# Attention denominators: reciprocals taken with heads on partitions and spread over features by split-precision matmuls, with new constants built on GpSimd

A Trainium2 kernel in raw Bass, reviewed for correctness before it was run.

## The reference

~~~python
import numpy as np
import jax
import jax.numpy as jnp
def _softmax(x, axis=-1):
    return jax.nn.softmax(x, axis=axis)
def _gelu(x):
    return jax.nn.gelu(x, approximate=True)
def _silu(x):
    return jax.nn.silu(x)
def _sigmoid(x):
    return jax.nn.sigmoid(x)
def _layernorm(x, axis=-1, eps=1e-05):
    m = jnp.mean(x, axis=axis, keepdims=True)
    v = jnp.var(x, axis=axis, keepdims=True)
    return (x - m) / jnp.sqrt(v + eps)
def _scatter_add(tgt, idx, src, axis=0):
    return tgt.at[idx].add(src)
def _segment_sum(src, seg, n):
    return jax.ops.segment_sum(src, seg, n)
kernel_name = 'mk_seq_preln_d1_jaxref_r4_aad26a'
def setup_inputs(seed: int=0):
    np.random.seed(seed)
    _w = jnp.asarray
    def _L0_attn_setup():
        import jax, jax.numpy as jnp
        import numpy as np
        N_HEADS = 16
        CHUNK = 128
        def _phi(x):
            return jax.nn.elu(x) + 1.0
        key = jax.random.key(seed)
        ks = jax.random.split(key, 5)
        d = 256
        scale = (2.0 / (d + d)) ** 0.5
        W = lambda k: jax.random.normal(k, (d, d), jnp.float32) * scale
        return {'x': jax.random.normal(ks[0], (4, 1024, d), jnp.float32), 'Wq': W(ks[1]), 'bq': jnp.zeros((d,), jnp.float32), 'Wk': W(ks[2]), 'bk': jnp.zeros((d,), jnp.float32), 'Wv': W(ks[3]), 'bv': jnp.zeros((d,), jnp.float32), 'Wo': W(ks[4]), 'bo': jnp.zeros((d,), jnp.float32)}
    _L0_attn_in = _L0_attn_setup()
    def _L0_ffn_setup():
        import jax, jax.numpy as jnp
        import numpy as np
        B, S, H, F, G = (8, 512, 256, 1024, 128)
        EPS = 1e-05
        def _dequant(q, scales, g):
            K, N = q.shape
            w = (q.astype(jnp.float32) - 128.0).reshape(K // g, g, N) * scales[:, None, :]
            return w.reshape(K, N)
        key = jax.random.key(seed)
        ks = jax.random.split(key, 8)
        x = jax.random.normal(ks[0], (B, S, H), dtype=jnp.float32)
        ln_gamma = jnp.ones((H,), jnp.float32)
        ln_beta = jnp.zeros((H,), jnp.float32)
        fc1_q = jax.random.randint(ks[1], (H, F), 0, 64, dtype=jnp.int32)
        fc2_q = jax.random.randint(ks[2], (F, H), 0, 64, dtype=jnp.int32)
        fc1_scales = jax.random.uniform(ks[3], (H // G, F), jnp.float32) * 0.02 + 0.001
        fc2_scales = jax.random.uniform(ks[4], (F // G, H), jnp.float32) * 0.02 + 0.001
        fc1_bias = jax.random.normal(ks[5], (F,), jnp.float32) * 0.02
        fc2_bias = jax.random.normal(ks[6], (H,), jnp.float32) * 0.02
        return {'x': x, 'ln_gamma': ln_gamma, 'ln_beta': ln_beta, 'fc1_q': fc1_q, 'fc1_scales': fc1_scales, 'fc1_bias': fc1_bias, 'fc2_q': fc2_q, 'fc2_scales': fc2_scales, 'fc2_bias': fc2_bias}
    _L0_ffn_in = _L0_ffn_setup()
    _d = {'L0_attn_x': _L0_attn_in['x'], 'L0_attn_Wq': _L0_attn_in['Wq'], 'L0_attn_bq': _L0_attn_in['bq'], 'L0_attn_Wk': _L0_attn_in['Wk'], 'L0_attn_bk': _L0_attn_in['bk'], 'L0_attn_Wv': _L0_attn_in['Wv'], 'L0_attn_bv': _L0_attn_in['bv'], 'L0_attn_Wo': _L0_attn_in['Wo'], 'L0_attn_bo': _L0_attn_in['bo'], 'L0_ffn_ln_gamma': _L0_ffn_in['ln_gamma'], 'L0_ffn_ln_beta': _L0_ffn_in['ln_beta'], 'L0_ffn_fc1_q': _L0_ffn_in['fc1_q'], 'L0_ffn_fc1_scales': _L0_ffn_in['fc1_scales'], 'L0_ffn_fc1_bias': _L0_ffn_in['fc1_bias'], 'L0_ffn_fc2_q': _L0_ffn_in['fc2_q'], 'L0_ffn_fc2_scales': _L0_ffn_in['fc2_scales'], 'L0_ffn_fc2_bias': _L0_ffn_in['fc2_bias']}
    _x0 = _d['L0_attn_x']
    _d['L0_attn_x'] = jax.random.normal(jax.random.fold_in(jax.random.key(seed), 1), (32, 512, 256), dtype=_x0.dtype)
    del _x0
    return _d
def reference(L0_attn_x, L0_attn_Wq, L0_attn_bq, L0_attn_Wk, L0_attn_bk, L0_attn_Wv, L0_attn_bv, L0_attn_Wo, L0_attn_bo, L0_ffn_ln_gamma, L0_ffn_ln_beta, L0_ffn_fc1_q, L0_ffn_fc1_scales, L0_ffn_fc1_bias, L0_ffn_fc2_q, L0_ffn_fc2_scales, L0_ffn_fc2_bias):
    def _L0_attn_ref(x, Wq, bq, Wk, bk, Wv, bv, Wo, bo):
        import jax, jax.numpy as jnp
        import numpy as np
        N_HEADS = 16
        CHUNK = 128
        def _phi(x):
            return jax.nn.elu(x) + 1.0
        b, s, dm = x.shape
        h = N_HEADS
        d = dm // h
        def proj(W, bias):
            y = x @ W.T + bias
            return y.reshape(b, s, h, d).transpose(0, 2, 1, 3).reshape(b * h, s, d)
        q = _phi(proj(Wq, bq))
        k = _phi(proj(Wk, bk))
        v = proj(Wv, bv)
        C = CHUNK
        n = s // C
        to_chunks = lambda t: t.reshape(b * h, n, C, d).transpose(1, 0, 2, 3)
        qc, kc, vc = (to_chunks(q), to_chunks(k), to_chunks(v))
        mask = jnp.tril(jnp.ones((C, C), bool))
        def step(carry, inp):
            S, z = carry
            qi, ki, vi = inp
            scores = jnp.einsum('bqd,bkd->bqk', qi, ki)
            scores = jnp.where(mask, scores, jnp.zeros((), scores.dtype))
            num = jnp.einsum('bqk,bkd->bqd', scores, vi) + jnp.einsum('bqd,bde->bqe', qi, S)
            kcum = jnp.cumsum(ki, axis=1) + z[:, None, :]
            den = jnp.sum(qi * kcum, axis=-1, keepdims=True)
            out = num / den
            S2 = S + jnp.einsum('bkd,bke->bde', ki, vi)
            z2 = z + ki.sum(axis=1)
            return ((S2, z2), out)
        init = (jnp.zeros((b * h, d, d), x.dtype), jnp.zeros((b * h, d), x.dtype))
        _, outs = jax.lax.scan(step, init, (qc, kc, vc))
        out = outs.transpose(1, 0, 2, 3).reshape(b, h, s, d).transpose(0, 2, 1, 3).reshape(b, s, dm)
        return out @ Wo.T + bo
    def _L0_ffn_ref(x, ln_gamma, ln_beta, fc1_q, fc1_scales, fc1_bias, fc2_q, fc2_scales, fc2_bias):
        import jax, jax.numpy as jnp
        import numpy as np
        B, S, H, F, G = (8, 512, 256, 1024, 128)
        EPS = 1e-05
        def _dequant(q, scales, g):
            K, N = q.shape
            w = (q.astype(jnp.float32) - 128.0).reshape(K // g, g, N) * scales[:, None, :]
            return w.reshape(K, N)
        residual = x
        mu = jnp.mean(x, axis=-1, keepdims=True)
        var = jnp.mean(jnp.square(x - mu), axis=-1, keepdims=True)
        h = (x - mu) * jax.lax.rsqrt(var + EPS) * ln_gamma + ln_beta
        hf = h.reshape(-1, H)
        w1 = _dequant(fc1_q, fc1_scales, G)
        y = hf @ w1 + fc1_bias
        y = jax.nn.silu(y)
        w2 = _dequant(fc2_q, fc2_scales, G)
        z = y @ w2 + fc2_bias
        return residual + 0.5 * z.reshape(residual.shape)
    x = L0_attn_x
    x = x + _L0_attn_ref(_layernorm(x, axis=-1), L0_attn_Wq, L0_attn_bq, L0_attn_Wk, L0_attn_bk, L0_attn_Wv, L0_attn_bv, L0_attn_Wo, L0_attn_bo)
    x = x + _L0_ffn_ref(_layernorm(x, axis=-1), L0_ffn_ln_gamma, L0_ffn_ln_beta, L0_ffn_fc1_q, L0_ffn_fc1_scales, L0_ffn_fc1_bias, L0_ffn_fc2_q, L0_ffn_fc2_scales, L0_ffn_fc2_bias)
    return x
_drawn_inputs = setup_inputs
def setup_inputs(seed=0):
    import zlib
    import numpy as np
    out = dict(_drawn_inputs(seed))
    spreads = {'L0_attn_bq': (0.0, 0.8),
     'L0_attn_bk': (0.0, 0.8),
     'L0_attn_bv': (0.0, 0.1),
     'L0_attn_bo': (0.0, 0.1),
     'L0_ffn_ln_gamma': (1.0, 0.2),
     'L0_ffn_ln_beta': (0.0, 0.1)}
    factors = {'L0_attn_Wq': 7.211, 'L0_attn_Wk': 3.922, 'L0_ffn_fc1_bias': 8.0, 'L0_ffn_fc2_bias': 8.0}
    for name, (base, spread) in spreads.items():
        noise = np.random.default_rng([zlib.crc32(name.encode()), seed]).standard_normal(out[name].shape)
        drawn = base * np.exp(spread * noise) if base else spread * noise
        out[name] = jnp.asarray(drawn.astype(out[name].dtype))
    for name, factor in factors.items():
        out[name] = (out[name] * factor).astype(out[name].dtype)
    return out
~~~

## The kernel before

This version passed the check below.

Parts that the change does not touch are left out, as marked.

~~~python
from contextlib import ExitStack
import concourse.bass as bass
from concourse import mybir
import numpy as np
F32 = mybir.dt.float32
F32R = mybir.dt.float32r
I32 = mybir.dt.int32
ALU = mybir.AluOpType
ACT = mybir.ActivationFunctionType
P = 128
EPS = 1e-5
class Event:
    def __init__(self, sem, per, step=1, early=0):
        self.sem, self.per, self.step, self.early = sem, per, step, early
    def done(self, instruction):
        return instruction.then_inc(self.sem, self.step)
    def value(self, batch, k):
        return (batch + self.early) * (self.per * self.step) + (k + 1) * self.step
class Waiter:
    def __init__(self, engine, i):
        self.engine, self.i, self.known = engine, i, {}
    def alone(self, event, shift=0, k=None):
        self.need(event, shift, k)
        self.engine.sem_inc(self.idle, 1)
    def need(self, event, shift=0, k=None):
# ... lines 26 to 30 left out
        if not isinstance(value, int) or value > 0:
            self.engine.wait_ge(event.sem, value)
def build(nc, x, wq_t, bq, wk_t, bk, wv_t, bv, wo_t, bo, gamma, beta, q1, sc1, b1, q2, sc2, b2, out):
    B, S, D = x.shape
    F = q1.shape[1]
    HEADS = 16
    HD = D // HEADS
    C = S // P
    T = D // P
    HT = HEADS // T
    FT = F // P
    HALF = P // 2
    U = C * T
    PAIRS = HT // 2
    ROWS = 6 * HD
    HV = HT // 2
    G1, G2 = sc1.shape[0], sc2.shape[0]
    SLOTS = 4
    WARM, WARM_BETWEEN = 22, 5
    assert D == 2 * P and S == 4 * P and HD == 16 and G1 == T and G2 == FT
    x_v = x.rearrange("b (c p) d -> b p c d", p=P)
    out_v = out.rearrange("b (c p) d -> b p c d", p=P)
    with ExitStack() as ctx:
        def sb(name, shape, dtype=F32):
            return ctx.enter_context(nc.sbuf_tensor(name, shape, dtype))
        def bank(name):
            return ctx.enter_context(nc.psum_tensor(name, [P, 512], F32))
        def sem(name):
            return ctx.enter_context(nc.semaphore(name))
        w_hi = {n: sb(f"w{n}_hi", [P, T, D], F32R) for n in "qkvo"}
        w_lo = {n: sb(f"w{n}_lo", [P, T, D], F32R) for n in "qkvo"}
        w1_q = sb("w1_q", [P, T, F], F32R)
        w2_hi, w2_lo = sb("w2_hi", [P, FT, D], F32R), sb("w2_lo", [P, FT, D], F32R)
        ident = sb("ident", [P, P])
        head_ones = sb("head_ones", [P, P])
        causal = sb("causal", [P, P])
        head_one = sb("head_one", [P, 32])
        ones = sb("ones", [P, 1])
        table_warm = sb("table_warm", [P, 1])
        minus_half = sb("minus_half", [P, 2, C])
        bias_qk = sb("bias_qk", [P, 2, T])
        bias_qkm = sb("bias_qkm", [P, 2, T])
        bias_qk1 = sb("bias_qk1", [P, 2, T])
        scale_1 = sb("scale_1", [P, T, FT])
        bias_1 = sb("bias_1", [P, FT])
        beta_w1 = sb("beta_w1", [P, T, FT])
        bias_1in = sb("bias_1in", [P, FT])
        gamma_c, beta_c, bv_c = sb("gamma_c", [P, T]), sb("beta_c", [P, T]), sb("bv_c", [P, T])
        bias_o = sb("bias_o", [P, D])
        bias_2 = sb("bias_2", [P, D])
        x_in = sb("x_in", [P, C, D])
        xb = sb("xb", [P, C, D])
        x_hat = sb("x_hat", [P, C, D])
        xt_hi, xt_lo = sb("xt_hi", [P, T, S], F32R), sb("xt_lo", [P, T, S], F32R)
        clip = sb("clip", [P, 2, S])
        phi_q, phi_k = sb("phi_q", [P, T, S]), sb("phi_k", [P, T, S])
        qk = sb("qk", [P, T, S])
        rden_tok = sb("rden_tok", [P, T, C, HT])
        k_stack, q_stack = sb("k_stack", [ROWS, T, PAIRS, S], F32R), sb("q_stack", [ROWS, T, PAIRS, 2, S], F32R)
        k_tok = sb("k_tok", [P, C, D])
        v_pad = sb("v_pad", [P, C, HT * T // 2, 4, HD])
        probs = [sb(f"probs{n}", [P, HT, P]) for n in range(2)]
        den_rows = sb("den_rows", [P, 2 * P])
        gt_hi, gt_lo = sb("gt_hi", [P, T, S], F32R), sb("gt_lo", [P, T, S], F32R)
        x1 = sb("x1", [P, C, D])
        hn2 = x_hat
        res = sb("res", [P, C, D])
        silu_f = sb("silu_f", [P, SLOTS, S])
        k_hi, k_lo = (silu_f[:, n * T:(n + 1) * T, :] for n in range(2))
        q_hi, q_lo = (tile_[:, :, :].rearrange("p h q -> p (h q)").rearrange("p (t s) -> p t s", t=T) for tile_ in probs)
        s_hi, s_lo = sb("s_hi", [P, FT, S], F32R), sb("s_lo", [P, FT, S], F32R)
        stats1, stats2 = sb("stats1", [P, C, 6]), sb("stats2", [P, C, 6])
# ... lines 103 to 115 left out
        k_rows, q_rows = (nc.dram_tensor(f"{n}_rows", [T, 2, P, S], F32, kind="Internal").ap() for n in "kq")
        num = [bank(f"num{t}") for t in range(T)]
        state_acc = bank("state_acc")
        sc = [bank(f"sc{r}") for r in range(2)]
        ring = [bank(f"ring{n}") for n in range(3)]
        RING = {"ht0": 2, "v1": 1, "kt1": 0, "f1a": 0, "f1b": 1, "f2a": 2, "f2b": 0, "f3a": 0, "f3b": 2, "f4a": 2, "f4b": 0, "rb0": 2,
                "f5a": 0, "f5b": 1, "f6a": 2, "f6b": 0, "rb1": 1, "f7a": 2, "f7b": 0, "xt0": 1, "xt1": 2, "k0": 1, "q0": 0, "z0": 0,
                "wo0": 2, "z1": 1}
        USES = list(RING)
        NEXT_USES = {"xt0", "xt1", "k0", "q0"}
        BORROWED = {"v0": state_acc, "kt0": state_acc, "ht1": num[0], "f0a": num[0], "f0b": num[1], "wo1": num[0]}
        FFN_USES = {"ht0", "ht1", "z0", "z1"} | {f"f{j}{ab}" for j in range(FT) for ab in "ab"}
        SCORES = {(0, 0): 0, (0, 1): 1, (1, 0): 0, (1, 1): 1, (2, 0): 0, (2, 1): 1, (3, 0): 0, (3, 1): 2,
                  (4, 0): 0, (4, 1): 2, (5, 0): 1, (5, 1): 2, (6, 0): 0, (6, 1): 1, (7, 0): 2, (7, 1): 0}
        STEPS = list(SCORES)
# ... lines 131 to 135 left out
        def qk_bank(is_q, m):
            return sc[is_q] if m else ring_bank("kq"[is_q] + "0")
        def by_head(ap):
            return flat(ap).rearrange("p (h q) -> p h q", h=HT)
        SCORE_TILES = (*(tile_[:, :, :] for tile_ in probs), by_head(phi_k[:, :, :]), by_head(clip[:, :, :]))
        SCORE_TILE = (0, 1, 0, 1, 0, 2, 1, 3)
        IN_PHI_K, IN_CLIP = (max(u for u in range(U) if SCORE_TILE[u] == n) for n in (2, 3))
        def masked_scores(u):
            return SCORE_TILES[SCORE_TILE[u]]
        def tile_before(u):
            earlier = [v for v in range(u) if SCORE_TILE[v] == SCORE_TILE[u]]
            return earlier[-1] if earlier else None
        state = k_tok[:, :, :].rearrange("p c (a x) -> p (c a) x", a=2)
        def state_sums(t):
            return state_acc[:, t * (C - 1) * 32:(t + 1) * (C - 1) * 32]
        def den_tok(t):
            return num[1][:, 2 * P:4 * P].rearrange("p (x g h) -> p g x h", x=2, h=32)[:, 2 * t:2 * t + 2, :, 0:HT]
        TAIL = ((num[1], num[0]), (state_acc, ring[0]), (ring[1], ring[2]))
        def ffn_bank(j, t, A):
            return ring_bank(f"f{j}{'ab'[t]}") if A else TAIL[j % 3][t]
        def z_bank(n, A):
            return ring_bank(f"z{n}") if A else sc[n]
        def ring_bank(use):
            return BORROWED[use] if use in BORROWED else ring[RING[use]]
        def ev(name, per, **more):
            return Event(sem(name), per, **more)
        load = ev("load", 1, step=16)
        ln1_st = ev("ln1_st", 1)
# ... lines 164 to 173 left out
        e_kh, e_kl, e_qh, e_ql = ev("e_kh", T), ev("e_kl", T), ev("e_qh", T), ev("e_ql", T)
        k_out, q_out = ([ev(f"{n}_out{t}", 1, step=16 * 2) for t in range(T)] for n in "kq")
        k_in = [ev(f"k_in{t}", 1, step=16 * 3) for t in range(T)]
        q_in = [ev(f"q_in{t}", 1, step=16 * 6) for t in range(T)]
        sc_pe = ev("sc_pe", U)
        masked = [ev(f"masked{r}", U) for r in range(2)]
        upd_pe, snap = ev("upd_pe", 1), ev("snap", T)
        num_pe = ev("num_pe", T)
        av_pe = ev("av_pe", U)
        den_pe, den_sb, den_tr, rden, rspread, rb_pe, rb_sb = ev("den_pe", 1), ev("den_sb", 1), ev("den_tr", 1), ev("rden", 1), ev("rspread", 1), ev("rb_pe", T), ev("rb_sb", T)
        attn, at_h, at_l = ev("attn", T), ev("at_h", T), ev("at_l", T)
        wo_pe, e_x1 = ev("wo_pe", C // 2), ev("e_x1", C // 2)
        ln2_st, ln2_mv, ln2_ve, ln2_r = ev("ln2_st", 1), ev("ln2_mv", 1), ev("ln2_ve", 1), ev("ln2_r", 1)
        res_c, ln2_b = ev("res_c", 1), ev("ln2_b", 1)
        x_again = ev("x_again", 1, step=16)
        e_hn2 = ev("e_hn2", C)
        F_ = dict(early=1)
        res_m, e_res = ev("res_m", 1, **F_), ev("e_res", 1, **F_)
        ht_pe, ht_h, ht_l = ev("ht_pe", T, **F_), ev("ht_h", T, **F_), ev("ht_l", T, **F_)
        f_pe = ev("f_pe", T * FT, **F_)
        f_a, f_b = ev("f_a", FT, **F_), ev("f_b", FT, **F_)
        silu, sh, sl = ev("silu", FT, **F_), ev("sh", FT, **F_), ev("sl", FT, **F_)
        z_pe, e_out = ev("z_pe", C // 2, **F_), ev("e_out", C // 2, **F_)
        store = ev("store", 2, step=16, **F_)
        Waiter.idle = sem("idle")
        p_const, p_bias, p_dma = sem("p_const"), sem("p_bias"), sem("p_dma")
        p_zero, p_late, p_xhat = sem("p_zero"), sem("p_late"), sem("p_xhat")
        p_wdma = {n: sem(f"p_wdma_{n}") for n in ("k", "q", "v", "o", "1", "2")}
        p_split_a, p_split_v, p_v, p_pe = sem("p_split_a"), sem("p_split_v"), sem("p_v"), sem("p_pe")
        LAST_READ = {
            "ht0": (ht_l, 0), "v1": (v_sb, 3), "kt1": (kt_sb, 1), "rb0": (rb_sb, 0),
            "rb1": (rb_sb, 1), "z0": (e_out, 0), "z1": (e_out, 1), "wo0": (e_x1, 0),
            "xt0": (xt_l, 0), "xt1": (xt_l, 1), "k0": (phi, 0), "q0": (phi, 1),
        } | {f"f{j}{ab}": ((f_a, f_b)["ab".index(ab)], j) for j in range(FT) for ab in "ab"}
        def batch_shift(use):
# ... lines 209 to 273 left out
        def pe_iteration(e, i, A, Fn, N, N2, preparation=None, bias_products=None):
# ... lines 275 to 382 left out
            def update_states():
                w.need(kt_sb, 0, 1)
                w.need(v_sb, 0, C - 2)
                for t in range(T):
                    for c in range(C - 1):
                        later = C - 1 - c
                        for pair in range(HT // 2):
                            rows = slice(32 * pair, 32 * pair + 32)
                            last = e.matmul(
                                state_sums(t)[rows, 32 * c:32 * (C - 1)].rearrange("p (n a x) -> p n a x", n=later, a=2),
                                k_tok[:, c, t * P + 32 * pair:t * P + 32 * pair + 32],
                                v_pad[:, c, t * HT // 2 + pair, 0:4:3, :][:, None, :, :].to_broadcast([P, later, 2, HD]),
                                start=(c == 0), stop=True, skip_group_check=True)
                upd_pe.done(last)
            def values(u):
                t, c = divmod(u, C)
                for r in range(2):
                    w.need(masked[r], 0, u)
                w.need(v_sb, 0, c)
                if c == 0 and Fn:
                    w.need(f_b, -1, 0)
                if u == C:
                    w.need(rden, 0)
                for odd in range(2):
                    for pair in range(HT // 2):
                        last = e.matmul(
                            num[t][32 * pair:32 * pair + 32, c * P:(c + 1) * P],
                            v_pad[:, c, t * HT // 2 + pair, 2 * odd:2 * odd + 2, :],
                            masked_scores(u)[:, 2 * pair + odd, :],
                            start=(c == 0 and odd == 0), stop=(odd == 1), skip_group_check=True)
                av_pe.done(last)
            def denominators():
                w.need(qkcum, 0)
                if Fn:
                    w.need(f_b, -1, 0)
                else:
                    w.need(attn, -1, 1)
                for t in range(T):
                    for half in range(2):
                        g = 2 * t + half
                        last = e.matmul(num[1][32 * g:32 * g + 32, 0:2 * P], head_one[:, :],
                                        qk[:, t, 2 * P * half:2 * P * (half + 1)], start=True, stop=True,
                                        skip_group_check=True)
                den_pe.done(last)
            def denominators_back():
                w.need(den_sb, 0)
                for x in range(2):
                    last = e.transpose(num[1][:, (2 + x) * P:(3 + x) * P], den_rows[:, x * P:(x + 1) * P], ident[:, :])
                den_tr.done(last)
            def spread_reciprocals(t):
                w.need(rspread, 0)
                free_bank(w, f"rb{t}", present)
                for c in range(C):
                    last = e.transpose(ring_bank(f"rb{t}")[:, c * P:(c + 1) * P],
                                       qk[:, t, c * P:(c + 1) * P], ident[:, :])
                rb_pe.done(last)
            def project_kq(m):
                if N:
                    pe_projection(e, w, "k", m, 1, present)
                    pe_projection(e, w, "q", m, 1, present)
            def project_v(n):
                if A:
                    w.need(xt_l)
                    pe_tokens(e, w, "v", (xt_hi, xt_lo), f"v{n}", present, v_pe)
            def output_projection():
                w.need(at_l)
                for n in range(2):
                    pe_tokens(e, w, "o", (gt_hi, gt_lo), f"wo{n}", present, wo_pe)
            if not A and N:
                first_transposes()
                for n in range(WARM_BETWEEN):
                    e.matmul(num[1][:, 0:P], ident[:, :], ident[:, :], start=True, stop=True)
                preparation()
                project_kq(0)
                project_kq(1)
                bias_products()
                return
            if not A:
                ffn_in()
                fc2(3, -2)
# ... lines 463 to 469 left out
            project_v(0)
            if Fn:
                ffn_in()
            project_v(1)
# ... lines 474 to 476 left out
            fc1(0)
            fc1(1)
            scores(1)
            fc1(2)
            update_states()
            values(0)
            denominators()
            scores(2)
            fc1(3)
            denominators_back()
            scores(3)
            values(1)
            values(2)
            from_state(1)
            fc1(4)
            scores(4)
            from_state(2)
            spread_reciprocals(0)
            values(3)
# ... lines 496 to 559 left out
        def ve_iteration(e, i, A, Fn, N, N2, preparation=(None, None, None)):
# ... lines 561 to 586 left out
            def ffn_scaled(j):
# ... lines 588 to 592 left out
                f_a.done(e.tensor_scalar(silu_f[:, j % SLOTS, :], ffn_bank(j, 0, A)[:, :], scale_1[:, 0, j:j + 1],
                                         bias_1[:, j:j + 1], ALU.mult, ALU.add))
            def ffn_sum(j):
                if not Fn:
                    return
                if not A and 0 < j < FT - 1:
                    ffn_scaled(j + 1)
                w.need(f_a, -1, j)
                w.need(f_pe, -1, T * j + 1)
                slot = silu_f[:, j % SLOTS, :]
                f_b.done(e.scalar_tensor_tensor(out=slot, in0=ffn_bank(j, 1, A)[:, :], scalar=scale_1[:, 1, j:j + 1],
                                                in1=slot, op0=ALU.mult, op1=ALU.add))
                if not A and j == 0:
                    ffn_scaled(1)
            def mask(u):
# ... lines 608 to 612 left out
            def snapshots(t):
                w.need(upd_pe, 0)
                ns = slice(t * (C - 1), (t + 1) * (C - 1))
                snap.done(e.tensor_tensor(
                    state[:, ns, :].rearrange("p n (g x) -> p n g x", x=32),
                    state_sums(t).rearrange("p (n x) -> p n x", x=32)[:, :, None, :].to_broadcast([P, C - 1, HT // 2, 32]),
                    head_ones[:, :].rearrange("p (g x) -> p g x", x=32)[:, None, :, :].to_broadcast([P, C - 1, HT // 2, 32]),
                    ALU.mult))
            def reciprocals():
                w.need(den_tr, 0)
                for t in range(T):
                    last = e.reciprocal(rden_tok[:, t, :, :].rearrange("p (a x) h -> p a x h", a=2), den_tok(t))
                rden.done(last)
            def attention(t):
                w.need(rb_sb, 0, t)
                w.need(num_pe, 0, t)
                attn.done(e.tensor_tensor(qk[:, t, :], num[t][:, :], qk[:, t, :], ALU.mult))
            def final(n, shift=-1, bank_=None):
                w.need(z_pe, shift, n)
                w.need(e_res, shift)
                w.need(store, shift - 1)
                if A and not N:
                    w.need(av_pe, 0, IN_CLIP)
                cs = slice(2 * n, 2 * n + 2)
                e_out.done(e.scalar_tensor_tensor(
                    out=clip[:, n, :], in0=(bank_ or z_bank(n, A))[:, :], scalar=0.5,
                    in1=res[:, cs, :].rearrange("p c d -> p (c d)"), op0=ALU.mult, op1=ALU.add))
            def residual():
                w.need(res_c, -1)
                w.need(e_out, -2)
                for c in range(C):
                    last = e.tensor_scalar(res[:, c, :], x1[:, c, :], res_mul[:, c:c + 1], res_add[:, c:c + 1],
                                           ALU.mult, ALU.add)
                res_m.done(last)
            def ffn_input_lo():
                for t in range(T):
                    w.need(ht_h, -1, t)
                    ht_l.done(e.scalar_tensor_tensor(
                        out=gt_lo[:, t, :], in0=ring_bank(f"ht{t}")[:, :], scalar=gamma_c[:, t:t + 1],
                        in1=gt_hi[:, t, :].bitcast(F32), op0=ALU.mult, op1=ALU.subtract))
            def input_norm():
                if Fn:
# ... lines 655 to 781 left out
        def ac_iteration(e, i, A, Fn, N, N2, preparation=None):
# ... lines 783 to 813 left out
            def exponentials(t, s):
                for n in (2 * t, 2 * t + 1):
# ... lines 816 to 826 left out
                    w.need(qk_clip, s, n)
                    qk_exp.done(e.activation(part, part, ACT.Exp, scale=-1.0))
            def values_out(n):
                for c in (2 * n, 2 * n + 1):
# ... lines 831 to 834 left out
                    v_sb.done(e.activation(
                        v_pad[:, c, :, 0:4:3, :],
                        ring_bank(f"v{n}")[:, h * D:(h + 1) * D].rearrange("p (r a x) -> p r a x", a=2, x=HD),
                        ACT.Copy))
            def ffn_norm():
                w.need(ln2_b, -1)
                for c in range(C):
                    e_hn2.done(e.activation(hn2[:, c, :], x1[:, c, :], ACT.Identity, bias=hn2_add[:, c:c + 1],
                                            scale=ln2_rstd[:, 1, c:c + 1]))
            def ffn_input_hi():
                for t in range(T):
                    w.need(wo_pe, -1)
                    w.need(ht_pe, -1, t)
                    ht_h.done(e.activation(gt_hi[:, t, :], ring_bank(f"ht{t}")[:, :], ACT.Copy,
                                           scale=gamma_c[:, t:t + 1]))
            def keys_out(n):
                w.need(kt_pe, 0, n)
                w.need(num_pe, -1)
                kt_sb.done(e.activation(k_tok[:, 2 * n:2 * n + 2, :],
                                        ring_bank(f"kt{n}")[:, :].rearrange("p (c d) -> p c d", c=2), ACT.Copy))
            def denominators_out():
                w.need(den_pe, 0)
                den_sb.done(e.activation(den_rows[:, :], num[1][:, 0:2 * P], ACT.Copy))
            def reciprocals_spread():
                w.need(rden, 0)
                rspread.done(e.activation(qk[:, :, :].rearrange("p t (c h x) -> p (t c h) x", c=C, x=HD),
                                          rden_tok[:, :, :, :].rearrange("p t c h -> p (t c h)")[:, :, None]
                                          .to_broadcast([P, U * HT, HD]), ACT.Copy))
            def reciprocals_out(t):
                w.need(rb_pe, 0, t)
                rb_sb.done(e.activation(qk[:, t, :], ring_bank(f"rb{t}")[:, :], ACT.Copy))
            def input_hi():
                for t in range(T):
                    w.need(v_pe, 0)
                    transposed_hi(f"xt{t}", t, xt_pe, xt_hi, 1, xt_h)
            def attention_hi(t):
                w.need(attn, 0, t)
                w.need(f_pe, -1)
                at_h.done(e.activation(gt_hi[:, t, :], qk[:, t, :], ACT.Copy))
            if Fn:
                e.activation(table_warm[:, 0:1], ones[:, 0:1], ACT.Silu)
                ffn_norm()
                ffn_input_hi()
            if A:
                values_out(0)
                values_out(1)
                keys_out(0)
                keys_out(1)
            ffn_scaled(0)
            ffn_scaled(1)
            ffn_silu(0)
            ffn_scaled(2)
            ffn_silu(1)
            if A:
                denominators_out()
            ffn_scaled(3)
            ffn_silu(2)
            if A:
                reciprocals_spread()
            ffn_scaled(4)
            ffn_silu(3)
            if A:
                reciprocals_out(0)
            ffn_scaled(5)
            ffn_silu(4)
            ffn_scaled(6)
            ffn_silu(5)
            if A:
# ... lines 903 to 926 left out
            ln1_r.done(e.tensor_tensor(rstd1[:, :], ve1[:, :], minus_half[:, 0, :], ALU.pow))
        def po_iteration(e, i, A, Fn, N, N2):
            w = Waiter(e, i)
            def ffn_lo(j):
                if not Fn:
                    return
                w.need(sh, -1, j)
                w.need(z_pe, -2)
                sl.done(e.tensor_tensor(s_lo[:, j, :], silu_f[:, j % SLOTS, :], s_hi[:, j, :].bitcast(F32), ALU.subtract))
            ffn_lo(0)
            ffn_lo(1)
            for j in range(2, FT):
                if A and j == FT - 2:
                    w.need(x_again, 0)
                    e_xb.done(e.tensor_tensor(xb[:, :, :], xb[:, :, :], bias_o[:, None, :].to_broadcast([P, C, D]), ALU.add))
                ffn_lo(j)
                if Fn and not A and j in (4, 5):
                    w.need(res_m, -1)
                    for c in (2 * j - 8, 2 * j - 7):
                        last = e.tensor_tensor(res[:, c, :], res[:, c, :], bias_2[:, :], ALU.add)
                    if j == 5:
                        e_res.done(last)
            if Fn and A:
                w.need(res_m, -1)
                e_res.done(e.tensor_tensor(res[:, :, :], res[:, :, :], bias_2[:, None, :].to_broadcast([P, C, D]), ALU.add))
            if N:
                for t in range(T):
                    w.need(kcum, 1, t)
                    w.need(phi, 1, 2 * t + 1)
                    qkcum.done(e.tensor_tensor(qk[:, t, :], qk[:, t, :], phi_q[:, t, :], ALU.mult))
            if A:
                w.need(ln2_ve, 0)
# ... lines 959 to 969 left out
        def sp_stack(e, w, t, s):
            w.need(e_kl, s, t)
            for n, part in enumerate((k_hi, k_lo)):
                e.dma_start(k_rows[t, n], part[:, t, :]).then_inc(k_out[t].sem, 16)
            w.need(e_ql, s, t)
            for n, part in enumerate((q_hi, q_lo)):
                e.dma_start(q_rows[t, n], part[:, t, :]).then_inc(q_out[t].sem, 16)
            w.need(k_out[t], s)
            for n, part in enumerate((0, 1, 0)):
                e.dma_start(k_stack[2 * HD * n:2 * HD * (n + 1), t, :, :].bitcast(F32),
                            k_rows[t, part].rearrange("(g r) n -> r g n", g=PAIRS)).then_inc(k_in[t].sem, 16)
            w.need(q_out[t], s)
            for n, part in enumerate((0, 0, 1)):
                for odd in range(2):
                    first = HD * (2 * n + odd)
                    e.dma_start(q_stack[first:first + HD, t, :, odd, :].bitcast(F32),
                                q_rows[t, part].rearrange("(g a r) n -> a r g n", g=PAIRS, a=2)[odd])\
                        .then_inc(q_in[t].sem, 16)
        def sp_iteration(e, i, A, Fn, N, N2, preparation=None):
            w = Waiter(e, i)
            def sp_store(n):
# ... lines 991 to 995 left out
            if N:
                for t in range(T):
                    sp_stack(e, w, t, 1)
            if Fn:
                sp_store(0)
            if preparation:
                preparation()
            if N:
                sp_load_again(e, w, 1, i + 1)
            if Fn:
                sp_store(1)
        def run(e, iteration, ffn_preparation=None, **first):
            iteration(e, 0, True, False, True, True, **first)
            if ffn_preparation:
                ffn_preparation()
            with e.Fori(1, B - 2) as i:
                iteration(e, i, True, True, True, True)
            iteration(e, B - 2, True, True, True, False)
            iteration(e, B - 1, True, True, False, False)
            iteration(e, B, False, True, False, False)
        def early(e, *events):
            for v in events:
                e.sem_inc(v.sem, v.per * v.step)
        block = ctx.enter_context(nc.Block())
        WORDER = "kqvo"
        V_W1, V_BIAS_O, V_BETA, V_W2, V_BIAS_2 = 3, 4, 5, 6, 7
        CONSTS = 6 + 6 + 1 + 1
        def stage_of(n):
            return stage_qkvo[n][:, 0:T, 0:D]
        def per_feature(ap):
            return ap.rearrange("(t p) -> p t", p=P)
        def on_all(ap):
            return ap.rearrange("(a d) -> a d", a=1).to_broadcast([P, D])
        @block.sync
        def _(e):
            e.dma_start(x_in[:, :, :], x_v[0]).then_inc(load.sem, 16)
            src = {"q": wq_t, "k": wk_t, "v": wv_t, "o": wo_t}
            for n in WORDER:
# ... lines 1034 to 1037 left out
            early(e, store)
            e.wait_ge(p_const, CONSTS - 1)
            e.wait_ge(p_zero, 1)
            sp_iteration(e, -1, False, False, True, True, lambda: e.wait_ge(p_v, V_W1))
            for n in range(2):
                e.dma_start(w2_i[n], q2[n * F // 2:(n + 1) * F // 2, :].rearrange("(g p) n -> p g n", p=P))\
                    .then_inc(p_wdma["2"], 16)
                e.dma_start(sc2_b[n][:, :, :],
                            sc2[n * FT // 2:(n + 1) * FT // 2, :].rearrange("(a g) n -> a g n", a=1)
                            .to_broadcast([P, FT // 2, D])).then_inc(p_wdma["2"], 16)
            with nc.allow_non_contiguous_dma("small vectors of the FFN, a feature per partition"):
                for dst, src in ((bias_1in[:, :], b1), *((scale_1[:, t, :], sc1[t]) for t in range(T))):
# ... lines 1050 to 1056 left out
            sp_iteration(e, B, False, True, False, False)
            e.wait_ge(store.sem, store.value(B - 1, 1))
        @block.scalar
        def _(e):
# ... lines 1061 to 1067 left out
            for n in WORDER:
                e.wait_ge(p_wdma[n], 16)
                e.activation(w_hi[n][:, :, :], stage_of(n), ACT.Copy).then_inc(p_split_a, 1)
            early(e, ht_h, silu, sh, f_a)
            e.wait_ge(p_v, 2)
            ac_iteration(e, -1, False, False, True, True)
            e.wait_ge(p_const, CONSTS)
            def weights_2_hi():
                e.wait_ge(p_v, V_W2)
                for n in range(2):
                    e.activation(w2_hi[:, n * FT // 2:(n + 1) * FT // 2, :], w2_f[n][:, :, :], ACT.Copy)\
                        .then_inc(p_split_a, 1)
            run(e, ac_iteration, preparation=weights_2_hi)
        @block.gpsimd
        def _(e):
            for tile_, value in ((ident, 0.0), (head_ones, 1.0), (causal, 1.0), (head_one, 1.0)):
                e.memset(tile_[:], value).then_inc(p_const, 1)
            e.memset(ones[:, :], 1.0).then_inc(p_const, 1)
            e.memset(minus_half[:, :, :], -0.5).then_inc(p_const, 1)
            e.wait_ge(p_const, 6)
            n = 6
            def select(ap, compare, base, pattern, mult, fill):
                nonlocal n
                e.affine_select(out=ap, in_=ap, compare_op=compare, fill=fill, base=base, pattern=pattern,
                                channel_multiplier=mult).then_inc(p_const, 1)
                n += 1
                e.wait_ge(p_const, n)
            select(ident[:, :], ALU.not_equal, 0, [[-1, P]], 1, 1.0)
            blocks = head_ones[:, :].rearrange("p (h x) -> p h x", x=HD)
            select(blocks, ALU.is_ge, 0, [[-HD, HT], [0, HD]], 1, 0.0)
            select(blocks, ALU.is_ge, HD - 1, [[HD, HT], [0, HD]], -1, 0.0)
            select(head_one[:, :], ALU.is_ge, 0, [[-HD, 32]], 1, 0.0)
            select(head_one[:, :], ALU.is_ge, HD - 1, [[HD, 32]], -1, 0.0)
            select(causal[:, :], ALU.is_ge, 0, [[1, P]], -1, 0.0)
            e.memset(q_stack[:, 0, :, :, :].bitcast(F32), 0.0).then_inc(p_const, 1)
            early(e, e_res, sl)
            po_norm(e, Waiter(e, -1), 1)
            e.wait_ge(xhat.sem, xhat.value(0, 0))
            e.memset(v_pad[:, :, :, :, :], 0.0).then_inc(p_const, 1)
            po_iteration(e, -1, False, False, True, True)
            e.wait_ge(p_v, V_BIAS_O)
            run(e, po_iteration, lambda: e.wait_ge(p_v, V_BIAS_2))
        @block.vector
        def _(e):
            def weights_lo(names):
                for n in names:
                    e.wait_ge(p_split_a, WORDER.index(n) + 1)
                    e.tensor_tensor(w_lo[n][:, :, :], stage_of(n), w_hi[n][:, :, :].bitcast(F32), ALU.subtract)\
                        .then_inc(p_split_v, 1)
            def projections():
                weights_lo("kq")
                e.wait_ge(p_bias, 16 * 2)
                e.tensor_scalar(bias_qk1[:, :, :], bias_qk[:, :, :], 1.0, None, ALU.add).then_inc(p_v, 1)
                e.tensor_scalar(bias_qkm[:, :, :], bias_qk[:, :, :], -1.0, None, ALU.mult).then_inc(p_v, 1)
            e.memset(q_stack[:, 1, :, :, :].bitcast(F32), 0.0).then_inc(p_zero, 1)
            early(e, ht_l, f_b, e_out, res_m)
            ve_norm_x(e, Waiter(e, -1), 1)
            def weights_1():
                weights_lo("vo")
                e.wait_ge(p_wdma["1"], 16 * T)
                for t in range(T):
                    last = e.tensor_scalar(w1_q[:, t, :], w1_i[t], -128.0, None, ALU.add)
                last.then_inc(p_v, 1)
            def weights_2():
                e.wait_ge(xt_pe.sem, xt_pe.value(1, T - 1))
                e.wait_ge(p_wdma["2"], 16 * 4)
                for n in range(2):
# ... lines 1135 to 1138 left out
            e.wait_ge(p_pe, 1)
            e.tensor_tensor(bias_o[:, :], num[0][:, 0:D], bias_o[:, :], ALU.add).then_inc(p_v, 1)
            e.tensor_scalar(beta_w1[:, :, :], num[0][:, D:D + T * FT].rearrange("p (t j) -> p t j", t=T), 1.0, None,
                            ALU.mult).then_inc(p_v, 1)
            def ffn_preparation():
                e.wait_ge(p_late, 16 * 4)
                e.tensor_scalar(bias_2[:, :], bias_2[:, :], 0.5, None, ALU.mult).then_inc(p_v, 1)
                e.wait_ge(p_v, V_BETA)
                e.tensor_tensor(beta_w1[:, :, :], beta_w1[:, :, :], scale_1[:, :, :], ALU.mult).then_inc(p_v, 1)
                e.wait_ge(p_v, V_BIAS_2 + 1)
                e.tensor_tensor(beta_w1[:, 0, :], beta_w1[:, 0, :], beta_w1[:, 1, :], ALU.add).then_inc(p_v, 1)
                e.wait_ge(p_v, V_BIAS_2 + 2)
                e.tensor_tensor(bias_1[:, :], beta_w1[:, 0, :], bias_1in[:, :], ALU.add).then_inc(p_v, 1)
            def weights_2_lo(n):
                e.wait_ge(p_split_a, len(WORDER) + 1 + n)
                rows = slice(n * FT // 2, (n + 1) * FT // 2)
                e.tensor_tensor(w2_lo[:, rows, :], w2_f[n][:, :, :], w2_hi[:, rows, :].bitcast(F32), ALU.subtract)                    .then_inc(p_split_v, 1)
                e.wait_ge(p_split_v, len(WORDER) + 2 - n)
            run(e, ve_iteration, ffn_preparation, preparation=(None, weights_2_lo, weights_2))
        @block.tensor
        def _(e):
            e.wait_ge(p_const, 7)
            early(e, ht_pe, f_pe, z_pe)
            def bias_products():
# ... lines 1163 to 1172 left out
                last.then_inc(p_pe, 1)
            pe_iteration(e, -1, False, False, True, True, lambda: e.wait_ge(p_split_v, 2), bias_products)
            e.wait_ge(p_split_v, len(WORDER))
            run(e, pe_iteration)
_INS = ["x", "wq_t", "bq", "wk_t", "bk", "wv_t", "bv", "wo_t", "bo", "gamma", "beta", "q1", "sc1", "b1", "q2", "sc2", "b2"]
def kernel(L0_attn_x, L0_attn_Wq, L0_attn_bq, L0_attn_Wk, L0_attn_bk, L0_attn_Wv, L0_attn_bv, L0_attn_Wo, L0_attn_bo,
# ... lines 1179 to 1189 left out
    for name in _INS:
        a = np.ascontiguousarray(values[name])
        arrays[f"in_{name}"] = a
        args.append(nc.dram_tensor(f"in_{name}", a.shape, mybir.dt.from_np(a.dtype), kind="ExternalInput").ap())
    out = nc.dram_tensor("out", arrays["in_x"].shape, F32, kind="ExternalOutput").ap()
# ... lines 1195 to 1198 left out
~~~

## The change

The change shortens the path from the attention denominators to their reciprocals. The denominator matmuls now place each head's sum, twice, on its own partition, so one reciprocal over `num[1][:, 0:P]` replaces the copy out, the two transposes back and the strided reciprocals. ScalarE and GpSimd split the reciprocals into high and low float32r parts, and two matmuls per feature tile against the 0/1 matrix `spread` sum the parts and broadcast them over the 16 features of each head. The masks `row_kind` and the matrix `spread` are built once on GpSimd before the first batch.

~~~diff
--- before.py
+++ after.py
@@ -63,9 +63,9 @@
         w2_hi, w2_lo = sb("w2_hi", [P, FT, D], F32R), sb("w2_lo", [P, FT, D], F32R)
         ident = sb("ident", [P, P])
         head_ones = sb("head_ones", [P, P])
         causal = sb("causal", [P, P])
-        head_one = sb("head_one", [P, 32])
+        head_one = sb("head_one", [P, 2, 32])
         ones = sb("ones", [P, 1])
         table_warm = sb("table_warm", [P, 1])
         minus_half = sb("minus_half", [P, 2, C])
         bias_qk = sb("bias_qk", [P, 2, T])
@@ -84,14 +84,16 @@
         xt_hi, xt_lo = sb("xt_hi", [P, T, S], F32R), sb("xt_lo", [P, T, S], F32R)
         clip = sb("clip", [P, 2, S])
         phi_q, phi_k = sb("phi_q", [P, T, S]), sb("phi_k", [P, T, S])
         qk = sb("qk", [P, T, S])
-        rden_tok = sb("rden_tok", [P, T, C, HT])
         k_stack, q_stack = sb("k_stack", [ROWS, T, PAIRS, S], F32R), sb("q_stack", [ROWS, T, PAIRS, 2, S], F32R)
         k_tok = sb("k_tok", [P, C, D])
         v_pad = sb("v_pad", [P, C, HT * T // 2, 4, HD])
         probs = [sb(f"probs{n}", [P, HT, P]) for n in range(2)]
-        den_rows = sb("den_rows", [P, 2 * P])
+        rden_full = sb("rden_full", [P, 2, P])
+        rden_parts = sb("rden_parts", [P, 2, P], F32R)
+        spread = sb("spread", [P, 2, P], F32R)
+        row_kind = sb("row_kind", [P, 4, 4])
         gt_hi, gt_lo = sb("gt_hi", [P, T, S], F32R), sb("gt_lo", [P, T, S], F32R)
         x1 = sb("x1", [P, C, D])
         hn2 = x_hat
         res = sb("res", [P, C, D])
@@ -147,11 +149,10 @@
             return earlier[-1] if earlier else None
         state = k_tok[:, :, :].rearrange("p c (a x) -> p (c a) x", a=2)
         def state_sums(t):
             return state_acc[:, t * (C - 1) * 32:(t + 1) * (C - 1) * 32]
-        def den_tok(t):
-            return num[1][:, 2 * P:4 * P].rearrange("p (x g h) -> p g x h", x=2, h=32)[:, 2 * t:2 * t + 2, :, 0:HT]
         TAIL = ((num[1], num[0]), (state_acc, ring[0]), (ring[1], ring[2]))
+        P_KIND, P_SPREAD = 6, 6 + T * 32 // HT + 1
         def ffn_bank(j, t, A):
             return ring_bank(f"f{j}{'ab'[t]}") if A else TAIL[j % 3][t]
         def z_bank(n, A):
             return ring_bank(f"z{n}") if A else sc[n]
@@ -179,9 +180,10 @@
         masked = [ev(f"masked{r}", U) for r in range(2)]
         upd_pe, snap = ev("upd_pe", 1), ev("snap", T)
         num_pe = ev("num_pe", T)
         av_pe = ev("av_pe", U)
-        den_pe, den_sb, den_tr, rden, rspread, rb_pe, rb_sb = ev("den_pe", 1), ev("den_sb", 1), ev("den_tr", 1), ev("rden", 1), ev("rspread", 1), ev("rb_pe", T), ev("rb_sb", T)
+        den_pe, rden, rden_low, rden_made = ev("den_pe", 1), ev("rden", 1), ev("rden_low", 1), ev("rden_made", 1)
+        rb_pe, rb_sb = ev("rb_pe", T), ev("rb_sb", T)
         attn, at_h, at_l = ev("attn", T), ev("at_h", T), ev("at_l", T)
         wo_pe, e_x1 = ev("wo_pe", C // 2), ev("e_x1", C // 2)
         ln2_st, ln2_mv, ln2_ve, ln2_r = ev("ln2_st", 1), ev("ln2_mv", 1), ev("ln2_ve", 1), ev("ln2_r", 1)
         res_c, ln2_b = ev("res_c", 1), ev("ln2_b", 1)
@@ -195,8 +197,9 @@
         silu, sh, sl = ev("silu", FT, **F_), ev("sh", FT, **F_), ev("sl", FT, **F_)
         z_pe, e_out = ev("z_pe", C // 2, **F_), ev("e_out", C // 2, **F_)
         store = ev("store", 2, step=16, **F_)
         Waiter.idle = sem("idle")
+        p_spread = sem("p_spread")
         p_const, p_bias, p_dma = sem("p_const"), sem("p_bias"), sem("p_dma")
         p_zero, p_late, p_xhat = sem("p_zero"), sem("p_late"), sem("p_xhat")
         p_wdma = {n: sem(f"p_wdma_{n}") for n in ("k", "q", "v", "o", "1", "2")}
         p_split_a, p_split_v, p_v, p_pe = sem("p_split_a"), sem("p_split_v"), sem("p_v"), sem("p_pe")
@@ -419,23 +422,23 @@
                     w.need(attn, -1, 1)
                 for t in range(T):
                     for half in range(2):
                         g = 2 * t + half
-                        last = e.matmul(num[1][32 * g:32 * g + 32, 0:2 * P], head_one[:, :],
-                                        qk[:, t, 2 * P * half:2 * P * (half + 1)], start=True, stop=True,
-                                        skip_group_check=True)
+                        for q in range(2):
+                            c = 2 * half + q
+                            last = e.matmul(num[1][32 * g:32 * g + 32, 0:P], head_one[:, q, :],
+                                            qk[:, t, c * P:(c + 1) * P], start=(q == 0), stop=(q == 1),
+                                            skip_group_check=True)
                 den_pe.done(last)
-            def denominators_back():
-                w.need(den_sb, 0)
-                for x in range(2):
-                    last = e.transpose(num[1][:, (2 + x) * P:(3 + x) * P], den_rows[:, x * P:(x + 1) * P], ident[:, :])
-                den_tr.done(last)
             def spread_reciprocals(t):
-                w.need(rspread, 0)
+                w.need(rden_made, 0)
+                if not Fn:
+                    e.wait_ge(p_spread, P_SPREAD)
                 free_bank(w, f"rb{t}", present)
-                for c in range(C):
-                    last = e.transpose(ring_bank(f"rb{t}")[:, c * P:(c + 1) * P],
-                                       qk[:, t, c * P:(c + 1) * P], ident[:, :])
+                rows = slice(t * 2 * 32, (t + 1) * 2 * 32)
+                for half in range(2):
+                    last = e.matmul(ring_bank(f"rb{t}")[:, half * 2 * P:(half + 1) * 2 * P],
+                                    spread[rows, half, :], rden_parts[rows, :, :].rearrange("p q n -> p (q n)"), start=True, stop=True)
                 rb_pe.done(last)
             def project_kq(m):
                 if N:
                     pe_projection(e, w, "k", m, 1, present)
@@ -482,9 +485,8 @@
             values(0)
             denominators()
             scores(2)
             fc1(3)
-            denominators_back()
             scores(3)
             values(1)
             values(2)
             from_state(1)
@@ -618,12 +620,10 @@
                     state_sums(t).rearrange("p (n x) -> p n x", x=32)[:, :, None, :].to_broadcast([P, C - 1, HT // 2, 32]),
                     head_ones[:, :].rearrange("p (g x) -> p g x", x=32)[:, None, :, :].to_broadcast([P, C - 1, HT // 2, 32]),
                     ALU.mult))
             def reciprocals():
-                w.need(den_tr, 0)
-                for t in range(T):
-                    last = e.reciprocal(rden_tok[:, t, :, :].rearrange("p (a x) h -> p a x h", a=2), den_tok(t))
-                rden.done(last)
+                w.need(den_pe, 0)
+                rden.done(e.reciprocal(rden_full[:, 0, :], num[1][:, 0:P]))
             def attention(t):
                 w.need(rb_sb, 0, t)
                 w.need(num_pe, 0, t)
                 attn.done(e.tensor_tensor(qk[:, t, :], num[t][:, :], qk[:, t, :], ALU.mult))
@@ -851,16 +851,17 @@
                 w.need(kt_pe, 0, n)
                 w.need(num_pe, -1)
                 kt_sb.done(e.activation(k_tok[:, 2 * n:2 * n + 2, :],
                                         ring_bank(f"kt{n}")[:, :].rearrange("p (c d) -> p c d", c=2), ACT.Copy))
-            def denominators_out():
-                w.need(den_pe, 0)
-                den_sb.done(e.activation(den_rows[:, :], num[1][:, 0:2 * P], ACT.Copy))
-            def reciprocals_spread():
+            def reciprocals_low():
                 w.need(rden, 0)
-                rspread.done(e.activation(qk[:, :, :].rearrange("p t (c h x) -> p (t c h) x", c=C, x=HD),
-                                          rden_tok[:, :, :, :].rearrange("p t c h -> p (t c h)")[:, :, None]
-                                          .to_broadcast([P, U * HT, HD]), ACT.Copy))
+                if not Fn:
+                    e.wait_ge(p_spread, P_SPREAD)
+                for q in range(2):
+                    e.activation(rden_parts[:, q, :], rden_full[:, 0, :], ACT.Copy, scale=row_kind[:, 2 + q, 0:1])
+                for q in (1, 0):
+                    last = e.activation(rden_full[:, q, :], rden_full[:, 0, :], ACT.Copy, scale=row_kind[:, q, 0:1])
+                rden_low.done(last)
             def reciprocals_out(t):
                 w.need(rb_pe, 0, t)
                 rb_sb.done(e.activation(qk[:, t, :], ring_bank(f"rb{t}")[:, :], ACT.Copy))
             def input_hi():
@@ -884,14 +885,12 @@
             ffn_scaled(1)
             ffn_silu(0)
             ffn_scaled(2)
             ffn_silu(1)
-            if A:
-                denominators_out()
             ffn_scaled(3)
             ffn_silu(2)
             if A:
-                reciprocals_spread()
+                reciprocals_low()
             ffn_scaled(4)
             ffn_silu(3)
             if A:
                 reciprocals_out(0)
@@ -932,11 +931,16 @@
                     return
                 w.need(sh, -1, j)
                 w.need(z_pe, -2)
                 sl.done(e.tensor_tensor(s_lo[:, j, :], silu_f[:, j % SLOTS, :], s_hi[:, j, :].bitcast(F32), ALU.subtract))
+            def reciprocal_parts():
+                w.need(rden_low, 0)
+                rden_made.done(e.tensor_tensor(rden_parts[:, :, :], rden_full[:, :, :], rden_parts[:, :, :].bitcast(F32), ALU.subtract))
             ffn_lo(0)
             ffn_lo(1)
             for j in range(2, FT):
+                if A and j == 3:
+                    reciprocal_parts()
                 if A and j == FT - 2:
                     w.need(x_again, 0)
                     e_xb.done(e.tensor_tensor(xb[:, :, :], xb[:, :, :], bias_o[:, None, :].to_broadcast([P, C, D]), ALU.add))
                 ffn_lo(j)
@@ -1018,9 +1022,9 @@
                 e.sem_inc(v.sem, v.per * v.step)
         block = ctx.enter_context(nc.Block())
         WORDER = "kqvo"
         V_W1, V_BIAS_O, V_BETA, V_W2, V_BIAS_2 = 3, 4, 5, 6, 7
-        CONSTS = 6 + 6 + 1 + 1
+        CONSTS = 6 + 8 + 1 + 1
         def stage_of(n):
             return stage_qkvo[n][:, 0:T, 0:D]
         def per_feature(ap):
             return ap.rearrange("(t p) -> p t", p=P)
@@ -1095,17 +1099,43 @@
             select(ident[:, :], ALU.not_equal, 0, [[-1, P]], 1, 1.0)
             blocks = head_ones[:, :].rearrange("p (h x) -> p h x", x=HD)
             select(blocks, ALU.is_ge, 0, [[-HD, HT], [0, HD]], 1, 0.0)
             select(blocks, ALU.is_ge, HD - 1, [[HD, HT], [0, HD]], -1, 0.0)
-            select(head_one[:, :], ALU.is_ge, 0, [[-HD, 32]], 1, 0.0)
-            select(head_one[:, :], ALU.is_ge, HD - 1, [[HD, 32]], -1, 0.0)
+            heads = head_one[:, :, :].rearrange("p q (d h) -> p (q d) h", h=HT)
+            select(heads, ALU.is_ge, 0, [[0, 64 // HT], [-HD, HT]], 1, 0.0)
+            select(heads, ALU.is_ge, HD - 1, [[0, 64 // HT], [HD, HT]], -1, 0.0)
+            select(head_one[:, 0, :], ALU.is_ge, 2 * HT - 1, [[-1, 32]], 0, 0.0)
+            select(head_one[:, 1, :], ALU.is_ge, -2 * HT, [[1, 32]], 0, 0.0)
             select(causal[:, :], ALU.is_ge, 0, [[1, P]], -1, 0.0)
             e.memset(q_stack[:, 0, :, :, :].bitcast(F32), 0.0).then_inc(p_const, 1)
             early(e, e_res, sl)
             po_norm(e, Waiter(e, -1), 1)
+            def reciprocal_rows(e):
+                kinds = row_kind[:, :, :].rearrange("p (k q) g -> p k q g", k=2)
+                ones_at = rden_full[:, :, :].rearrange("p a (h x) -> p a h x", x=HD)
+                e.memset(row_kind[:, :, :], 1.0).then_inc(p_spread, 1)
+                e.memset(rden_full[:, :, :], 0.0).then_inc(p_spread, 1)
+                e.wait_ge(p_spread, 2)
+                e.affine_select(out=kinds, in_=kinds, compare_op=ALU.is_ge, fill=0.0, base=0,
+                                pattern=[[-HT, 2], [-2 * HT, 2], [-32, 4]], channel_multiplier=1).then_inc(p_spread, 1)
+                e.wait_ge(p_spread, 3)
+                e.affine_select(out=kinds, in_=kinds, compare_op=ALU.is_ge, fill=0.0, base=2 * HT - 1,
+                                pattern=[[0, 2], [2 * HT, 2], [32, 4]], channel_multiplier=-1).then_inc(p_spread, 1)
+                e.wait_ge(p_spread, 4)
+                e.tensor_tensor(row_kind[:, :, 0:2], row_kind[:, :, 0:2], row_kind[:, :, 2:4], ALU.add).then_inc(p_spread, 1)
+                e.wait_ge(p_spread, 5)
+                e.tensor_tensor(row_kind[:, :, 0:1], row_kind[:, :, 0:1], row_kind[:, :, 1:2], ALU.add).then_inc(p_spread, 1)
+                for n in range(T * 32 // HT):
+                    t, d = divmod(n, 32 // HT)
+                    e.wait_ge(p_spread, P_KIND + n)
+                    e.affine_select(out=ones_at, in_=ones_at, compare_op=ALU.not_equal, fill=1.0, base=-(64 * t + HT * d),
+                                    pattern=[[-32, 2], [-1, HT], [0, HD]], channel_multiplier=1).then_inc(p_spread, 1)
+                e.wait_ge(p_spread, P_SPREAD - 1)
+                e.tensor_tensor(spread[:, :, :], rden_full[:, :, :], rden_full[:, :, :], ALU.mult).then_inc(p_spread, 1)
             e.wait_ge(xhat.sem, xhat.value(0, 0))
             e.memset(v_pad[:, :, :, :, :], 0.0).then_inc(p_const, 1)
             po_iteration(e, -1, False, False, True, True)
+            reciprocal_rows(e)
             e.wait_ge(p_v, V_BIAS_O)
             run(e, po_iteration, lambda: e.wait_ge(p_v, V_BIAS_2))
         @block.vector
         def _(e):
~~~

## The check

The check is the build for the chip, then a run in the instruction-level simulator with its race detector on. The run must end, and the outputs must be finite and agree with the reference within bounds. The ways it can end:

A. it passes
B. a data race: two accesses to the same memory (SBUF, PSUM or DRAM) that nothing orders, a PSUM bank conflict among them
C. a semaphore race: a wait that different increments can meet, or an increment or clear that is not ordered with a wait and can change what the wait sees
D. deadlock or hang: instructions wait on each other for ever, whether the build finds the cycle, the simulator stops, or the run times out
E. NaN or inf turns up in an output or on the way
F. wrong values: finite, but they differ from the reference by more than the check allows
G. a read of memory that was never written or still holds another tile's data, or an access out of bounds
H. the build refuses the kernel: no space, an operand or instruction that the hardware rules do not allow, or a check of the builder such as low-precision accumulation
I. the chip stops the program with an error

## The review, before the run

**`rden_full` in the first batch (least trusted).** `reciprocal_rows` on GpSimd uses `rden_full` as scratch. It does a memset, eight in-place `affine_select`s through `ones_at`, and then reads the tile to make `spread`. It runs after `po_iteration(e, -1, ...)`. In batch 0, VectorE writes the same bytes with `rden.done(e.reciprocal(rden_full[:, 0, :], num[1][:, 0:P]))`, whose only wait is `w.need(den_pe, 0)`.

- `den_pe(0)` follows `w.need(qkcum, 0)`. `qkcum` for batch 0 is issued inside `po_iteration(-1)` with shift 1, before `reciprocal_rows` in GpSimd's program order, so that chain does not cover the scratch work.
- After `reciprocal_rows`, GpSimd waits on `p_v` and enters `po_iteration(0)` with `Fn` false, so `ffn_lo` returns at once. Its next event is `rden_made`, which waits on `rden_low`, and that follows `rden`. Every later GpSimd event is therefore downstream of the VectorE write.
- Between those points only `p_spread` leaves GpSimd. ScalarE waits for it after `w.need(rden, 0)`, and PE waits for it after `w.need(rden_made, 0)`. VectorE never waits for it.

The GpSimd scratch writes and the final scratch read therefore have no order against the VectorE reciprocal. In time the small constant operations probably finish before the first denominators, because the stack DMAs and the scores come first. That is timing, not an edge. If the order flipped, `spread` or the reciprocals would be corrupted.

**`rden_full` and `rden_parts` in later batches: safe.** `attention` waits `rb_sb`, which follows `rb_pe`, `rden_made` and `rden_low`. VectorE has seen all readers before its next reciprocal. ScalarE waits `rb_pe` for both tiles in `reciprocals_out` before it rewrites `rden_parts`.

**ScalarE in-place order: safe.** The `q` loop `(1, 0)` writes slot 1 first and overwrites slot 0 last. `rden_low` sits on that last instruction.

**PSUM `num[1]`: safe.** Four quadrants are each written by a pair with `start=(q == 0)` and then accumulation. The Trainium skill's PSUM page confines the flag clearing to bank and written quadrants, so the groups stay apart. `values(C)` waits `rden` before reusing the bank. All 128 rows are written before the reciprocal reads them.

**`qk` reuse: safe.** `reciprocals_out` overwrites it after `rb_pe`, which PE issues after the denominator reads.

**Counts: safe.**
- `p_spread` gets 2 memsets, 2 selects, 2 adds, 8 selects and 1 multiply, which is 15. `P_KIND` is 6 and `P_SPREAD` is 6 + 8 + 1 = 15.
- `p_const` gets 6 memsets, 8 selects and 2 later memsets, which is 16 and matches `CONSTS`.

**Deadlock: none found.** GpSimd waits `rden_low` before `ffn_lo(3)`, and ScalarE issues `reciprocals_low` before `ffn_silu(3)`. PE reaches `denominators` before it needs `rden_made`.

**Layout and numerics: safe.**
- Row `32g + 16q + 8k + h` holds head h of chunk `2*half + q`, and k chooses the high or low copy.
- `row_kind[:, q, 0]` keeps rows of chunk parity q. `row_kind[:, 2 + q, 0]` keeps only their k = 1 rows.
- The subtraction leaves the rounded high part in k = 0 rows and the remainder in k = 1 rows.
- `spread` sums both copies into columns `16h + x`. Output columns `half * 256 + q * 128 + n` match the sequence order.
- Both operands of the new matmul are F32R, with K = 64 starting at partition 0 or 64.

**Space.** The large tiles sum to 208384 bytes per partition. The visible small tiles and the new ones add about 4.1 KB. The Trainium skill's SBUF page gives about 208 KiB (212992 bytes) usable, leaving roughly 0.5 KB for the few small tiles in the omitted lines. This is tight but likely fits.

Chances: A 12%, B 76%, C 2%, D 2%, E 1%, F 2%, G 1%, H 4%, I 0%.

Forecast: B

## The result

The version failed with a data race.

~~~text
RaceCondition: Single-core race (core 0)
WRITE(rden_full) without proper synchronization with prior op READ(rden_full) which is Pool instruction #40, but this WRITE is only synchronized with Pool instructions through #25.
Prior Instruction I-958 :  PL TensorTensor wait:S[p_spread]>=14 out=[dt.float32r@spread_set:[[256, 128], [1, 256]]] in=[dt.float32@rden_full_set:[[256, 128], [1, 256]], dt.float32@rden_full_set:[[256, 128], [1, 256]]] op=AluOpType.mult  update:S[p_spread]++1
Current Instruction I-1253 : DVE Reciprocal wait:S[den_pe]>=1 out=[dt.float32@rden_full_set:[[256, 128], [1, 128]]] in=[dt.float32@num1_set:[[512, 128], [1, 128]]]  update:S[rden]++1
~~~

## The repair

A later version passed the same check. Against the failing version:

~~~diff
--- before.py
+++ after.py
@@ -616,18 +616,20 @@
                 w.need(upd_pe, 0)
                 ns = slice(t * (C - 1), (t + 1) * (C - 1))
                 snap.done(e.tensor_tensor(
                     state[:, ns, :].rearrange("p n (g x) -> p n g x", x=32),
                     state_sums(t).rearrange("p (n x) -> p n x", x=32)[:, :, None, :].to_broadcast([P, C - 1, HT // 2, 32]),
                     head_ones[:, :].rearrange("p (g x) -> p g x", x=32)[:, None, :, :].to_broadcast([P, C - 1, HT // 2, 32]),
                     ALU.mult))
             def reciprocals():
                 w.need(den_pe, 0)
+                if not Fn:
+                    e.wait_ge(p_spread, P_SPREAD)
                 rden.done(e.reciprocal(rden_full[:, 0, :], num[1][:, 0:P]))
             def attention(t):
                 w.need(rb_sb, 0, t)
                 w.need(num_pe, 0, t)
                 attn.done(e.tensor_tensor(qk[:, t, :], num[t][:, :], qk[:, t, :], ALU.mult))
             def final(n, shift=-1, bank_=None):
                 w.need(z_pe, shift, n)
                 w.need(e_res, shift)
                 w.need(store, shift - 1)
~~~

## Why

**The fault.** The new function `reciprocal_rows` runs on GpSimd and borrows `rden_full` as scratch. It clears the tile and puts ones into it with in-place `affine_select`s through `ones_at`. It then reads the whole tile in `e.tensor_tensor(spread[:, :, :], rden_full[:, :, :], rden_full[:, :, :], ALU.mult)`. VectorE later writes the first half of the same tile with `rden.done(e.reciprocal(rden_full[:, 0, :], num[1][:, 0:P]))`, whose only wait is `w.need(den_pe, 0)`.

**Matching the message.** The prior instruction is a Pool TensorTensor with `op=AluOpType.mult`, two `rden_full` inputs and `wait:S[p_spread]>=14`. In the code, `P_SPREAD` is 6 + 2·32/8 + 1 = 15, and the multiply waits for `P_SPREAD - 1`, which is 14. The current instruction waits `S[den_pe]>=1`. For `ev("den_pe", 1)`, `value(0, 0)` is 1, so this is batch 0.

**Why `den_pe` does not cover it.** PE issues the denominators after `w.need(qkcum, 0)`. For batch 0, GpSimd issues `qkcum` inside `po_iteration(e, -1, False, False, True, True)`, and `reciprocal_rows(e)` is called after that. So the chain from `qkcum` through `den_pe` to VectorE starts from GpSimd work that precedes the scratch use.

The tool says VectorE is ordered with Pool instructions only through #25, and the read is #40. `reciprocal_rows` issues 2 + 2 + 2 + 8 + 1 = 15 instructions. If they are numbered consecutively and waits take no number, they are #26 to #40. Then the known order ends just before the function begins. This numbering is an inference.

**Why no other edge covers it.** Until GpSimd reaches `reciprocal_parts`, only `p_spread` reports the scratch work. ScalarE waits for it in `reciprocals_low`, and PE waits for it in `spread_reciprocals`. Both waits come after `rden` or `rden_made`, so both lie downstream of the VectorE write. They protect the readers of `row_kind` and `spread`, and do nothing for the VectorE write of `rden_full`.

**The repair.** It adds `e.wait_ge(p_spread, P_SPREAD)` before the reciprocal. The fifteenth increment belongs to the multiply itself. Each later step of the function waits for the count reached by the one before, so 15 means that every scratch write and the last read have finished. This is a real order between the two engines, so it cures the fault and does not merely quiet the check. The later version passed.

The guard `if not Fn:` limits the wait to batch 0, since `run` starts with `iteration(e, 0, True, False, True, True, **first)` and every later iteration has `Fn` true. VectorE's own order carries the edge into later batches, and `p_spread` is never incremented again. No cycle arises: `reciprocal_rows` waits only on its own `p_spread` counts, the `qkcum` instructions ahead of it on GpSimd already precede `den_pe`, and the `po_norm` between them waits for `ln1_ve` and `xhat`, which VectorE issues before the batch 0 reciprocal.

Nothing else was touched. The new head layout, the split into parts, the spreading matmuls and the in-place ScalarE order play no part in the fault; they passed unchanged in the later version. The existing `p_spread` waits on ScalarE and PE now follow from `rden` as well. Whether the check would pass without them was not run. Giving the function a scratch tile of its own would also remove the conflict, but space is tight; not run.

**Not settled.** The message does not name the instruction numbered #25. It also does not say whether the simulated times of the two accesses came near each other. The tool reports a missing order, and no wrong value was shown.

## On a chip

The hazard is real on a chip, because engines run separate instruction streams ordered only by semaphores (the Trainium skill's architecture page). If the reciprocal ran before the GpSimd work finished, batch 0's reciprocals could be overwritten, and `spread`, which is built once and used in every batch, could be wrong. Nothing shown says whether the timing would ever allow it: much other work precedes the first denominators, but no run measured the gap.

## The review in hindsight

The review named the fault, its place and its letter. The deciding step was to follow the `den_pe` chain back to GpSimd: "`qkcum` for batch 0 is issued inside `po_iteration(-1)` with shift 1, before `reciprocal_rows` in GpSimd's program order". It then listed who waits on `p_spread` and concluded "VectorE never waits for it". The tool reports the same gap, with the same multiply as the prior reader and the same reciprocal as the writer.

The review noted that the constants would probably finish in time and still treated the missing edge as the fault. That was the right standard for a check with a race detector.

The space figure depends on padding. The visible small tiles outside the review's 208384 bytes sum to 3888 bytes per partition without padding and to 4064 if each is rounded up to 32 bytes, which "about 4.1 KB" matches. The build fitted, as the review expected.

## What to carry to other kernels

When one-time setup borrows a tile as scratch, list every engine that later touches the tile, its first writer included, and find for each a wait that follows the last scratch access. A wait held by a reader downstream of that writer does not protect the writer. Of an engine's own work, a dependency chain through it covers at most what that engine issued up to the signalling instruction, so compare program positions and do not rely on the setup being short.
